# A change to a kernel

A Trainium2 kernel in raw Bass. Each change is traced through the code before it is run; then its result is given, and at the end why.

## The inputs

From the reference program:

~~~python
kernel_name = 'mk_xattn_seq_d4_seqx_r8_3a2d96'
~~~

The reference program's inputs, by name, type and shape:

~~~text
x: float32 [8, 100, 128]
ctx_1024: float32 [8, 1444, 128]
mask_Bx1xSxS2_bf0: bool [8, 1, 100, 1444]
L0_xattn_wq: float32 [128, 128]
L0_xattn_wk: float32 [128, 128]
L0_xattn_wv: float32 [128, 128]
L0_xattn_wo: float32 [128, 128]
L0_xattn_bo: float32 [128]
L0_xattn_gq: float32 [128]
L0_xattn_gkv: float32 [128]
L1_xattn_Wq: float32 [128, 128]
L1_xattn_bq: float32 [128]
L1_xattn_Wk: float32 [128, 128]
L1_xattn_bk: float32 [128]
L1_xattn_Wv: float32 [128, 128]
L1_xattn_bv: float32 [128]
L1_xattn_Wo: float32 [128, 128]
L1_xattn_bo: float32 [128]
L1_xattn_gamma: float32 [128]
L1_xattn_beta: float32 [128]
L2_xattn_Wq: float32 [128, 128]
L2_xattn_bq: float32 [128]
L2_xattn_Wk: float32 [128, 128]
L2_xattn_bk: float32 [128]
L2_xattn_Wv: float32 [128, 128]
L2_xattn_bv: float32 [128]
L2_xattn_W1: float32 [512, 128]
L2_xattn_b1: float32 [512]
L2_xattn_W2: float32 [128, 512]
L2_xattn_b2: float32 [128]
L2_xattn_ln_g: float32 [128]
L2_xattn_ln_b: float32 [128]
L3_xattn_Wq: float32 [128, 128]
L3_xattn_bq: float32 [128]
L3_xattn_Wk: float32 [128, 128]
L3_xattn_bk: float32 [128]
L3_xattn_Wv: float32 [128, 128]
L3_xattn_bv: float32 [128]
L3_xattn_ln_gamma: float32 [128]
L3_xattn_ln_beta: float32 [128]
~~~

## The kernel

This version passes the check below. Parts that the changes do not touch are left out, as marked.

~~~python
from contextlib import ExitStack
import numpy as np
import concourse.bass as bass
from concourse import mybir
F32 = mybir.dt.float32
F16 = mybir.dt.float16
BF16 = mybir.dt.bfloat16
U8 = mybir.dt.uint8
I32 = mybir.dt.int32
ALU = mybir.AluOpType
ACT = mybir.ActivationFunctionType
AX = mybir.AxisListType.X
B, S, D = 8, 100, 128
KEYS = 1444
H, DH = 16, 8
T, HT = 4, 4
QW = HT * S
FF = 512
NCH = 12
LONG = KEYS - (KEYS // NCH) * NCH
ROWS = [KEYS // NCH + (c < LONG) for c in range(NCH)]
COL = [sum(ROWS[:c]) for c in range(NCH + 1)]
SPANS = [(0, 4, ROWS[0]), (4, NCH, ROWS[4])]
GROUPS = [range(0, 4), range(4, 8), range(8, 12)]
# ... lines 25 to 31 left out
ROW = {n: i for i, n in enumerate(
    ["gq", "bo0", "bv1", "bo1", "g1", "b1", "bv2", "g2", "b2", "ff2", "bv3", "g3", "b3"])}
COLC = {n: i for i, n in enumerate(["gkv", "bk1", "bk2", "bk3", "bq2", "ffb0", "ffb1", "ffb2", "ffb3"])}
NG = [3, 3, 0, 3]
# ... lines 36 to 46 stand in the diff
ACC_AT = 3
class Unit:
    def __init__(self, layer, batch):
        self.L, self.batch = layer, batch
        self.par = batch % 2
        self.third = (B * (layer if layer < 2 else 2) + batch) % 3
    def rows_of(self, tile):
        return tile[:, self.batch, :]
def build(nc, ctx_in, ctxT_in, x_in, mask_in, w_qkv, w_o, w_1, w_2, rows_in, cols_in, bq_in, which_in, headmask_in, heads_in,
          ident_in, causal_in, out):
    with ExitStack() as es:
        def sb(name, shape, dt=F32):
            return es.enter_context(nc.sbuf_tensor(name, shape, dt))
# ... lines 60 to 66 left out
        wo = sb("wo", [128, 2, D])
        w1 = sb("w1", [128, FF])
        w2 = sb("w2", [128, FF // 128, D])
        rows = sb("rows", [S, len(ROW), D])
# ... lines 71 to 77 left out
        ident = sb("ident", [128, 128])
        ident16 = sb("ident16", [128, 128], F16)
        identb = sb("identb", [128, 128], BF16)
# ... lines 81 to 89 left out
        xall = sb("xall", [S, B, D])
        ssqx = sb("ssqx", [S, B])
        rinvx = sb("rinvx", [S, B])
        mask8 = sb("mask8", [S, KEYS], U8)
        maskb = sb("maskb", [S, KEYS], BF16)
# ... lines 95 to 101 left out
        ct = sb("ct", [128, 2, 2, KEYS], F16)
        kf = sb("kf", [128, KEYS])
# ... lines 104 to 110 stand in the diff
        qx = sb("qx", [PARTS + 1, 3, T, HT, S], F16)
        mx = sb("mx", [128, 2, T * QW], F16)
        mneg = sb("mneg", [S, H], F16)
        mrow = sb("mrow", [H, S], F16)
        probs = sb("probs", [128, PR, QW])
        osb = sb("osb", [128, QW])
        osum = sb("osum", [S, 2, H])
        oatt = sb("oatt", [S, 2, D])
        oT = sb("oT", [128, S])
        y = sb("y", [S, 2, D])
        squared = sb("squared", [S, 2, D])
        mv = sb("mv", [S, 2, 2])
# ... lines 123 to 129 stand in the diff
        v2 = sb("v2", [S, H, DH + 1])
        kbd2 = sb("kbd2", [128, H, S])
        sc2 = sb("sc2", [S, H, S])
        max2 = sb("max2", [S, H])
        pT2 = sb("pT2", [S, H, S])
        att2 = sb("att2", [S, D])
        aT2 = sb("aT2", [128, S])
        hT = sb("hT", [128, FF // 128, S])
        outsb = sb("outsb", [S, D])
# ... lines 139 to 142 left out
        G = NG
        one, no2 = [1, 1, 0, 1], [1, 1, 0, 0]
# ... lines 145 to 153 stand in the diff
            "sexp_ready": STEPS, "probs_ready": STEPS, "pv_done": STEPS,
            "acc_copied": one, "o_filled": one, "o_read": one, "o_normal": [0, 1, 0, 0], "oT_filled": no2,
            "oT_ready": no2, "wo_filled": no2, "wo_read": no2,
            "var_ready": [0, 1, 0, 1], "rstd_ready": [0, 1, 0, 1], "x_next": no2, "out_ready": [0, 0, 0, 1],
            "out_sent": [0, 0, 0, 16],
            "own_power": [1, 0, 0, 0], "squares_ready": [1, 0, 0, 0], "own_o": [1, 1, 0, 3], "own_y": [0, 1, 0, 0],
            "own_ln": [0, 4, 0, 4], "own_rinv": [1, 0, 0, 0],
        }
# ... lines 162 to 170 stand in the diff
        setup_names = ["const_in", "pool_ready", "ones_ready", "acc_zero", "wk_ready", "x_ready", "rest_ready", "x_power", "x_root", "setup",
                       "mask_in_all", "mask_counted", "flag_filled", "flag_ready"]
        sem = {name: es.enter_context(nc.semaphore(name)) for name in list(PER) + setup_names}
# ... lines 174 to 184 left out
        def at(name, u, k):
            return sem[name], max(B * sum(PER[name][:u.L]) + PER[name][u.L] * u.batch + k, 0)
        def groups():
            return [(list(g), COL[g[0]], COL[g[-1] + 1] - COL[g[0]], ROWS[g[0]]) for g in GROUPS]
# ... lines 189 to 195 left out
        def other_products(s, n, j):
            prep, top, post = s.prep, s.top, s.post
# ... lines 198 to 211 left out
            if s.att2 is not None:
                for use, name in (("cx2", "cx"), ("kqv2", "kqv"), ("s20", "s0"), ("pt20", "pt0"), ("s21", "s1"), ("pt21", "pt1"),
# ... lines 214 to 220 stand in the diff
                    if j == AT2_FF[name]:
                        uses.append((use, s.ff2))
            if n == FLAG_STAGE and j == NSTEP - 1:
# ... lines 224 to 237 stand in the diff
            while n <= last:
                run(stage_of(n, units), n)
# ... lines 240 to 249 left out
        def bank(use, u):
            return ring[SLOT[key(use, u)]]
# ... lines 252 to 262 left out
        UNITS = [Unit(layer, b) for layer in (0, 1, 3) for b in range(B)]
# ... lines 264 to 268 left out
        def _(sp):
# ... lines 270 to 274 left out
            def load(u):
                src = batch_of(ctx_in, u)
                sp.wait_ge(*at("ct_filled", u, 0))
# ... lines 278 to 281 left out
                             ).then_inc(sem["ctx_loaded"], 16)
            def load_transposed(u, before):
# ... lines 284 to 292 stand in the diff
                sp.wait_ge(*at("k_lo", u, g + 1))
                sp.wait_ge(*at(f"krep_in{g}", u, PER[f"krep_in{g}"][u.L] * -1))
                sp.dma_start(kept[u.par, :, :, c0:c0 + n], kp[:, :, c0:c0 + n]).then_inc(sem[f"k_kept{g}"], 16)
            def replicate(u, g, before, steps):
                _, c0, n, _ = groups()[g]
                sp.wait_ge(*at(f"k_kept{g}", u, 16))
                if before is not None:
                    sp.wait_ge(*at("sexp_ready", before, steps))
# ... lines 301 to 321 left out
                             ).then_inc(sem["out_sent"], 16)
# ... lines 323 to 334 left out
                                 ).then_inc(sem["mask_loaded"], 16)
# ... lines 336 to 367 left out
            sp.wait_ge(sem["out_sent"], 16 * B)
        @block.gpsimd
        def _(pool):
            def low_part(u, g, src, dst, reads, done):
                _, c0, n, _ = groups()[g]
# ... lines 373 to 375 left out
            def context(u, g, before):
                _, c0, n, _ = groups()[g]
# ... lines 378 to 380 left out
                pool.tensor_copy(ct[:, u.par, 0, c0:c0 + n], ctf[:, c0:c0 + n]).then_inc(sem["ct_high"], 1)
# ... lines 382 to 384 left out
            def root(u):
                k, names = (1, ("var2_ready", "rstd2_ready")) if u.L == 2 else (0, ("var_ready", "rstd_ready"))
                pool.wait_ge(*at(names[0], u, 1))
                pool.tensor_tensor(rstd[:, k:k + 1], vare[:, k:k + 1], half[0:S, 0:1], ALU.pow).then_inc(sem[names[1]], 1)
            def spread2(u):
                pool.wait_ge(*at("kqv2_read", u, 1))
# ... lines 391 to 399 stand in the diff
                    pool.wait_ge(*at("sexp_ready", before, NSTEP))
                pool.wait_ge(*at("q_parts", u, 1))
# ... lines 402 to 421 left out
            def stage(s, n):
# ... lines 423 to 425 left out
                if s.att2 is not None:
                    spread2(s.att2)
# ... lines 428 to 444 stand in the diff
                pool.memset(vx[:, i, :, :], 0.0).then_inc(sem["pool_ready"], 1)
                pool.wait_ge(sem["pool_ready"], 2 + 2 * i)
# ... lines 447 to 449 left out
            pool.memset(v2[:, :, DH:DH + 1], 1.0).then_inc(sem["pool_ready"], 1)
# ... lines 451 to 453 left out
        def grouped(run, out, w, x, **flags):
            for g in range(0, out.shape[0], 32):
                m = min(32, out.shape[0] - g)
                last = run(out[g:g + m], w[:, g:g + m], x, **flags)
            return last
        @block.tensor
        def _(pe):
# ... lines 461 to 465 left out
            def context(u, g):
# ... lines 467 to 469 left out
                chunks, c0, _, r = groups()[g]
                for c in chunks:
                    to = chunk(c)[0] - c0
                    last = pe.transpose(ps[:, to:to + r], nat[0:r, c, :], ident[0:r, 0:r])
                last.then_inc(sem["ct_filled"], 1)
            def keys(u, g):
# ... lines 476 to 479 left out
                _, c0, n, _ = groups()[g]
# ... lines 481 to 484 left out
            def vals(u, g):
# ... lines 486 to 488 left out
                for i, c in enumerate(groups()[g][0]):
                    c0, r = chunk(c)
                    for j, (w, p) in enumerate(((0, 0), (1, 0), (0, 1))):
# ... lines 492 to 509 stand in the diff
                pe.wait_ge(*at("xT_ready", u, 1))
                ps = begin("q", u)
# ... lines 512 to 517 left out
                last.then_inc(sem["q_filled"], 1)
# ... lines 519 to 524 left out
            def max_product(u, j, masks):
                c, t = tile_of(j)
                c0, r = chunk(c)
# ... lines 528 to 591 left out
            def output(u):
# ... lines 593 to 600 stand in the diff
                ps = begin("OT", u)
                grouped(pe.matmul, ps[:, 0:S], oatt[:, 0, :], ident[0:S, 0:S], start=True, stop=True).then_inc(sem["oT_filled"], 1)
            def project(u):
                pe.wait_ge(*at("oT_ready", u, 1))
# ... lines 605 to 615 stand in the diff
                    pe.matmul(ps[32 * t:32 * t + 32, S:2 * S], wq[:, 2, t, 0:32], cx2[:, 1, :], start=True, stop=True)
                grouped(pe.matmul, ps[0:S, 2 * S:2 * S + D], cx2[:, 0, :], wv[:, 2, :], start=True, stop=True
                        ).then_inc(sem["kqv2_filled"], 1)
            def scores2(u, t):
                if t == 0:
                    pe.wait_ge(*at("kbd2_ready", u, 1))
                ps = begin(f"s2{t}", u)
# ... lines 623 to 634 stand in the diff
                    pe.wait_ge(*at("pt2_read", u, T))
# ... lines 636 to 640 left out
                if t == T - 1:
                    last.then_inc(sem["o2_filled"], 1)
            def attention_back2(u):
                pe.wait_ge(*at("att2_ready", u, 1))
                ps = begin("at2", u)
                grouped(pe.matmul, ps[:, 0:S], att2[:, :], ident[0:S, 0:S], start=True, stop=True).then_inc(sem["at2_filled"], 1)
# ... lines 647 to 653 left out
            def feed_forward2(u):
                pe.wait_ge(*at("h2_read", u, FF // 128))
                ps = begin("w2", u)
                for j in range(FF // 128):
                    last = grouped(pe.matmul, ps[0:S, 0:D], hT[:, j, :], w2[:, j, :], start=(j == 0), stop=(j == FF // 128 - 1),
                                   skip_group_check=True)
                last.then_inc(sem["w2_filled"], 1)
            def layer2(s, j):
                if s.att2 is not None:
# ... lines 663 to 666 left out
                    for t in range(T):
                        if j == AT2[f"s{t}"]:
                            scores2(s.att2, t)
# ... lines 670 to 676 stand in the diff
                        attention_back2(s.ff2)
                    if j == AT2_FF["h"]:
# ... lines 679 to 686 left out
            def stage(s, n, masks=False):
                for j in range(NSTEP):
# ... lines 689 to 699 left out
                    for g in range(3):
                        if s.prep is not None and s.prep.L == 0 and j == AT[f"ct{g}"]:
                            context(s.prep, g)
# ... lines 703 to 709 stand in the diff
                        output(s.post)
                    if s.post is not None and s.post.L < 3 and j == AT["OT"]:
# ... lines 712 to 738 left out
        def _(act):
# ... lines 740 to 746 left out
            def keys(u, g, part):
                _, c0, n, _ = groups()[g]
# ... lines 749 to 753 left out
                dst, src = (kf[:, c0:c0 + n], kp[:, 0, c0:c0 + n])[part], bank(f"k{g}", u)[:, 0:n]
# ... lines 755 to 758 left out
            def vals(u, g):
                chunks, _, _, r = groups()[g]
# ... lines 761 to 763 left out
                a0, a1 = PAIRS * chunks[0], PAIRS * (chunks[-1] + 1)
# ... lines 765 to 786 stand in the diff
            def queries(u):
                act.wait_ge(*at("q_filled", u, 1))
                act.wait_ge(*at("q_parts", u, 0))
                act.copy(qh[:, :, :], bank("q", u)[0:PARTS, 0:T * S].rearrange("p (t s) -> p t s", t=T)).then_inc(sem["q_high"], 1)
            def maximum_rows(u):
                act.wait_ge(*at("mn_filled", u, 1))
                act.wait_ge(*at("mrow_in", u, 0))
                act.copy(mrow[:, :], bank("mn", u)[0:H, :].bitcast(F16)[:, 0:S]).then_inc(sem["mrow_ready"], 1)
            def exps(u, j):
# ... lines 796 to 798 left out
                act.activation(probs[0:r, j % PR, :], sexp[j % SR][0:r, 0:QW], ACT.Exp).then_inc(sem["probs_ready"], 1)
            def accumulated(u):
                act.wait_ge(*at("pv_done", u, STEPS[u.L]))
                act.copy(osb[:, :], acc[:, 0:QW]).then_inc(sem["acc_copied"], 1)
            def output_back(u):
                act.wait_ge(*at("oT_filled", u, 1))
                act.copy(oT[:, :], bank("OT", u)[:, 0:S]).then_inc(sem["oT_ready"], 1)
            def layer2(s, j):
                u = s.att2
                if u is not None:
                    if j == AT2["cx"]:
                        act.wait_ge(*at("cx2_filled", u, 1))
                        act.copy(cx2[:, 1, :], bank("cx2", u)[:, 0:S]).then_inc(sem["cx2_read"], 1)
                    if j == AT2["kqv"]:
                        act.wait_ge(*at("kqv2_filled", u, 1))
                        act.activation(k2[:, :], bank("kqv2", u)[:, 0:S], ACT.Identity, bias=cols[:, COLC["bk2"]:COLC["bk2"] + 1])
# ... lines 815 to 824 stand in the diff
                                     ).then_inc(sem["pt2_read"], 1)
                u = s.ff2
                if u is not None:
                    if j == AT2_FF["at"]:
                        act.wait_ge(*at("at2_filled", u, 1))
                        act.copy(aT2[:, :], bank("at2", u)[:, 0:S]).then_inc(sem["at2_read"], 1)
# ... lines 831 to 836 left out
            def stage(s, n):
                for j in range(NSTEP):
# ... lines 839 to 842 left out
                    for g in range(3):
# ... lines 844 to 848 left out
                        if s.prep is not None and s.prep.L == 1 and j == AT[f"mk{g}"]:
                            mask(s.prep, g)
                        if s.top is not None and j == AT[f"v{g}"]:
# ... lines 852 to 865 stand in the diff
                        act.activation(anymask[:, :], anymask[:, :], ACT.Copy, accum_out=maskcount[:, :]
# ... lines 867 to 869 left out
                    if n == FLAG_STAGE and j == NSTEP - 1:
                        act.wait_ge(sem["flag_filled"], 1)
                        act.copy(maskflag[:, :], bank("flag", None)[0:1, 0:1]).then_inc(sem["flag_ready"], 1)
            act.wait_ge(sem["const_in"], 16 * 15)
            pipeline(UNITS, stage)
        @block.vector
# ... lines 876 to 885 stand in the diff
                c0, c1, r = SPANS[part]
# ... lines 887 to 892 stand in the diff
            def queries(u):
                dve.wait_ge(*at("q_high", u, 1))
                dve.wait_ge(*at("q_spread", u, 0))
                dve.scalar_tensor_tensor(out=qs[:, :, :], in0=qh[:, :, :], scalar=headmask[:, HT:HT + 1],
                                         in1=bank("q", u)[0:PARTS, 0:T * S].rearrange("p (t s) -> p t s", t=T),
                                         op0=ALU.mult, op1=ALU.add).then_inc(sem["q_parts"], 1)
            def maximum(u, i):
# ... lines 900 to 902 left out
                src, dst = bank(f"smax{i}", u)[0:r, 0:QW], mx[0:r, u.par, QW * t:QW * t + QW]
# ... lines 904 to 908 left out
            def maxima(u, i):
# ... lines 910 to 1015 stand in the diff
                    for i in range(2):
                        if s.top is not None and j == AT[f"mt{i}"]:
# ... lines 1018 to 1048 left out
                              ).then_inc(sem["x_ready"], 1)
# ... lines 1050 to 1073 left out
    rows = np.stack([a[row[n]] for n in ROW])
# ... lines 1075 to 1101 left out
        args.append(nc.dram_tensor(f"in_{name}", value.shape, U8 if name == "mask" else F32, kind="ExternalInput").ap())
# ... lines 1103 to 1106 left out
~~~

## The check

Each version is built for the chip and then run in the instruction-level simulator with its race detector on. The run must end, and the outputs must be finite and agree with the reference within bounds. A version can fail by a data race, a semaphore race, a deadlock, NaN or inf, wrong values, a read of memory that it has not written, or a refusal by the build. The simulator fills memory that was never written with NaN and refuses most reads of bytes that still belong to an earlier tile.

## Change 1, to the kernel above

~~~diff
--- before.py
+++ after.py
@@ -36,11 +36,11 @@
 STEPS = [T * NCH, T * NCH, 0, T * NCH]
 EPS = [1e-6, 1e-5, 1e-5, 1e-6]
 NSTEP = NCH * T
-AT = {"ct0": 0, "ct1": 3, "ct2": 6, "O": 7, "k0": 9, "OT": 11, "k1": 12, "wo": 14, "k2": 15, "xT": 17, "q": 19,
-      "v0": 22, "v1": 24, "v2": 26, "mk0": 28, "mk1": 30, "mk2": 32, "mt0": 36, "mt1": 37, "mn": 41}
-AT2 = {"cx": 4, "kqv": 10, "s0": 16, "s1": 18, "s2": 20, "s3": 21, "max": 22, "exp": 28, "pt0": 30, "pt1": 32,
-       "pt2": 34, "pt3": 36, "o": 40, "scale": 45}
-AT2_FF = {"at": 1, "h": 8, "w2": 13}
+AT = {"ct0": 0, "ct1": 3, "ct2": 6, "O": 7, "k0": 9, "k1": 12, "OT": 13, "k2": 15, "wo": 16, "xT": 17, "q": 19,
+      "v0": 22, "v1": 24, "v2": 26, "mk0": 28, "mk1": 30, "mk2": 32, "scale": 30, "mt0": 36, "mt1": 37, "mn": 41}
+AT2 = {"cx": 4, "kqv": 7, "s0": 17, "s1": 19, "s2": 21, "s3": 23, "e0": 27, "e1": 28, "e2": 29, "e3": 30,
+       "pt0": 31, "pt1": 33, "pt2": 34, "pt3": 35, "o": 44}
+AT2_FF = {"out": 0, "scale": 13, "at": 18, "h": 23, "w2": 29}
 TOGETHER = 4
 VALUES_AT = [j // TOGETHER * TOGETHER + TOGETHER + SR - 1 for j in range(NSTEP)]
 LEAD = 13
@@ -104,7 +104,6 @@
         kp = sb("kp", [128, 2, KEYS], F16)
         krep = sb("krep", [PARTS + 1, 2, T, KEYS], F16)
         vx = sb("vx", [128, 2, NCH * PAIRS, VW])
-        xcur = sb("xcur", [S, D])
         xT = sb("xT", [128, S])
         qh = sb("qh", [PARTS, T, S], F16)
         qs = sb("qs", [PARTS, T, S], F16)
@@ -123,7 +122,6 @@
         vare = sb("vare", [S, 2])
         rstd = sb("rstd", [S, 2])
         xn = sb("xn", [S, 2, D])
-        x2 = sb("x2", [S, D])
         cx2 = sb("cx2", [128, 2, S])
         k2 = sb("k2", [128, S])
         q2 = sb("q2", [128, S])
@@ -145,9 +143,9 @@
         PER = {
             "ctx_loaded": [32, 16, 0, 16], "row_power": [1, 0, 0, 0], "ctx_normal": [1, 0, 0, 0],
             "ct_filled": [3, 0, 0, 0], "ct_read": [3, 0, 0, 0], "ct_high": G, "ct_low": G, "k_filled": G, "k_read": G, "k_lo": G,
-            "x_copied": one, "xT_filled": one, "xT_ready": one, "q_filled": one, "q_high": one,
+            "xT_filled": one, "xT_ready": one, "q_filled": one, "q_high": one,
             "q_parts": one, "q_spread": one, "v_filled": G, "v_ready": G,
-            "mask_loaded": [0, 16, 0, 0], "mask_copied": [0, 1, 0, 0], "mk_filled": [0, 3, 0, 0],
+            "mask_loaded": [0, 16, 0, 0], "mask_copied": [0, 3, 0, 0], "mk_filled": [0, 3, 0, 0],
             "mask_ready": [0, 3, 0, 0], "maskexp_in": [0, 32, 0, 0],
             "smax_ready": STEPS, "smax_used": STEPS, "mt_filled": [2, 2, 0, 2],
             "m_ready": [2, 2, 0, 2], "mn_filled": one, "mrow_ready": one, "mrow_in": [16, 16, 0, 16],
@@ -162,9 +160,9 @@
         for g in range(3):
             PER[f"krep_in{g}"] = [16 * 3 * bool(n) for n in NG]
             PER[f"k_kept{g}"] = [16 * bool(n) for n in NG]
-        for name, per in {"cx2_in": 32, "cx2_filled": 1, "cx2_read": 1, "kqv2_filled": 1, "kqv2_read": 1,
-                          "kbd2_ready": 1, "s2_filled": 4, "s2_read": 4, "max2_ready": 1, "less2_ready": 1,
-                          "exp2_ready": 1, "pt2_filled": 4, "pt2_read": 4, "o2_filled": 1, "o2_read": 1,
+        for name, per in {"cx2_in": 16, "cx2_filled": 1, "cx2_read": 1, "kqv2_filled": 1, "kqv2_read": 1,
+                          "kbd2_ready": 1, "s2_filled": 4, "s2_read": 4, "max2_ready": 4, "less2_ready": 4,
+                          "exp2_ready": 4, "pt2_filled": 4, "pt2_read": 4, "o2_filled": 1, "o2_read": 1,
                           "var2_ready": 1, "rstd2_ready": 1, "att2_ready": 1, "at2_filled": 1, "at2_read": 1,
                           "h2_filled": 1, "h2_read": 4, "w2_filled": 1, "w2_read": 1, "x2_next": 1, "own_2": 7}.items():
             PER[name] = [0, 0, per, 0]
@@ -214,7 +212,7 @@
                                   ("s22", "s2"), ("pt22", "pt2"), ("s23", "s3"), ("pt23", "pt3")):
                     if j == AT2[name]:
                         uses.append((use, s.att2))
-                if j == AT2["o"] - 1:
+                if j == AT2["o"]:
                     uses.append(("o2", s.att2))
             if s.ff2 is not None:
                 for use, name in (("at2", "at"), ("h2", "h"), ("w2", "w2")):
@@ -224,14 +222,14 @@
                 uses.append(("flag", None))
             return uses
         class Stage:
-            def __init__(self, load=None, prep=None, top=None, exp=None, post=None):
+            def __init__(self, ahead=None, load=None, prep=None, top=None, exp=None, post=None):
                 self.load, self.prep, self.top, self.exp, self.post = load, prep, top, exp, post
                 self.att2, self.ff2 = [Unit(2, u.batch) if u is not None and u.L == 3 else None
-                                       for u in (load, prep)]
+                                       for u in (ahead, load)]
         def stage_of(n, units):
             def unit(i):
                 return units[i] if 0 <= i < len(units) else None
-            return Stage(unit(n + 3), unit(n + 2), unit(n + 1), unit(n), unit(n - 1))
+            return Stage(unit(n + 4) if n >= 0 else None, unit(n + 3), unit(n + 2), unit(n + 1), unit(n), unit(n - 1))
         def pipeline(units, run, first=-3, last=None):
             n = first
             last = len(units) if last is None else last
@@ -284,9 +282,7 @@
                 sp.wait_ge(*at("ct_low", before, 3))
                 sp.dma_start(ctf[:, :], ctxT_in[u.batch]).then_inc(sem["ctx_loaded"], 16)
             def load2(u):
-                sp.wait_ge(*at("x_next", Unit(1, u.batch), 1))
                 sp.wait_ge(*at("kqv2_filled", u, 0))
-                sp.dma_start(x2[:, :], u.rows_of(xall)).then_inc(sem["cx2_in"], 16)
                 sp.dma_start(cx2[:, 0, :], ctxT_in[u.batch, :, 0:S]).then_inc(sem["cx2_in"], 16)
             def keep_keys(u, g):
                 _, c0, n, _ = groups()[g]
@@ -391,9 +387,10 @@
                 pool.tensor_tensor(kbd2[:, :, :], k2[:, :].unsqueeze(1).broadcast_to([128, H, S]),
                                    heads[:, :].unsqueeze(2).broadcast_to([128, H, S]), ALU.mult
                                    ).then_inc(sem["kbd2_ready"], 1)
-            def less_maximum(u):
-                pool.wait_ge(*at("max2_ready", u, 1))
-                pool.tensor_tensor(sc2[:, :, :], sc2[:, :, :], max2[:, :].unsqueeze(2).broadcast_to([S, H, S]), ALU.add
+            def less_maximum(u, t):
+                h = slice(HT * t, HT * t + HT)
+                pool.wait_ge(*at("max2_ready", u, t + 1))
+                pool.tensor_tensor(sc2[:, h, :], sc2[:, h, :], max2[:, h].unsqueeze(2).broadcast_to([S, HT, S]), ALU.add
                                    ).then_inc(sem["less2_ready"], 1)
             def spread(u, before):
                 if before is not None:
@@ -428,17 +425,21 @@
                 if s.prep is not None:
                     for g in range(3):
                         low_part(s.prep, g, kf, kp, "k_read", "k_lo")
-                if s.post is not None and s.post.L:
+                if s.ff2 is not None:
+                    root(s.ff2)
+                if s.post is not None and s.post.L == 3:
                     root(s.post)
                 if s.load is not None and s.load.L == 0:
                     squares(s.load)
                 if s.prep is not None:
                     spread(s.prep, s.post)
+                if s.post is not None and s.post.L == 1:
+                    root(s.post)
                 if s.load is not None and s.load.L == 0:
                     normalise(s.load)
                 if s.att2 is not None:
-                    less_maximum(s.att2)
-                    root(s.att2)
+                    for t in range(T):
+                        less_maximum(s.att2, t)
             pool.memset(half[:, :], -0.5).then_inc(sem["pool_ready"], 1)
             pipeline(UNITS, stage, last=-3)
             for i in range(2):
@@ -492,18 +493,22 @@
                         last = pe.matmul(ps[0:r, D * i:D * i + D], ct[:, u.par, p, c0:c0 + r], wv16[:, w, u.L, :],
                                          start=(j == 0), stop=(j == 2))
                 last.then_inc(sem["v_filled"], 1)
-            def mask(u, g):
-                if g == 0:
-                    pe.wait_ge(*at("mask_copied", u, 1))
+            def mask(u, g, masks):
+                pe.wait_ge(*at("mask_copied", u, g + 1))
                 ps = begin(f"mk{g}", u)
-                for i, c in enumerate(GROUPS[g]):
+                for i, c in enumerate(GROUPS[g] if masks else GROUPS[g][0:1]):
                     last = pe.transpose(ps[0:ROWS[c], :].bitcast(BF16)[:, S * i:S * i + S],
                                         maskb[:, COL[c]:COL[c] + ROWS[c]], identb[0:S, 0:S])
                 last.then_inc(sem["mk_filled"], 1)
             def inputs(u):
-                pe.wait_ge(*at("x_copied", u, 1))
+                if u is UNITS[0]:
+                    pe.wait_ge(sem["x_ready"], 1)
+                if u.L == 1:
+                    pe.wait_ge(*at("x_next", Unit(0, u.batch), 1))
+                if u.L == 3:
+                    pe.wait_ge(*at("x2_next", Unit(2, u.batch), 1))
                 ps = begin("xT", u)
-                grouped(pe.matmul, ps[:, 0:S], xcur[:, :], ident[0:S, 0:S], start=True, stop=True).then_inc(sem["xT_filled"], 1)
+                grouped(pe.matmul, ps[:, 0:S], u.rows_of(xall), ident[0:S, 0:S], start=True, stop=True).then_inc(sem["xT_filled"], 1)
             def queries(u):
                 if u is UNITS[0]:
                     pe.wait_ge(sem["rest_ready"], 1)
@@ -593,8 +598,7 @@
                 pe.wait_ge(*at("acc_copied", u, 1))
                 ps = begin("O", u)
                 for t in range(T):
-                    last = grouped(pe.matmul, ps[0:S, 128 * t:128 * t + 128], osb[:, S * t:S * t + S], ident[:, :], start=True,
-                                   stop=True)
+                    last = pe.transpose(ps[0:S, 128 * t:128 * t + 128], osb[:, S * t:S * t + S], ident[:, :])
                 last.then_inc(sem["o_filled"], 1)
             def output_back(u):
                 pe.wait_ge(*at("o_normal" if u.L else "o_read", u, 1))
@@ -605,11 +609,12 @@
                 ps = begin("wo", u)
                 grouped(pe.matmul, ps[0:S, 0:D], oT[:, :], wo[:, u.L, :], start=True, stop=True).then_inc(sem["wo_filled"], 1)
             def context_input2(u):
-                pe.wait_ge(*at("cx2_in", u, 32))
+                pe.wait_ge(*at("x_next", Unit(1, u.batch), 1))
                 ps = begin("cx2", u)
-                grouped(pe.matmul, ps[:, 0:S], x2[:, :], ident[0:S, 0:S], start=True, stop=True).then_inc(sem["cx2_filled"], 1)
+                grouped(pe.matmul, ps[:, 0:S], u.rows_of(xall), ident[0:S, 0:S], start=True, stop=True).then_inc(sem["cx2_filled"], 1)
             def keys_queries_values2(u):
                 pe.wait_ge(*at("cx2_read", u, 1))
+                pe.wait_ge(*at("cx2_in", u, 16))
                 ps = begin("kqv2", u)
                 grouped(pe.matmul, ps[:, 0:S], wk[:, 2, :], cx2[:, 0, :], start=True, stop=True)
                 for t in range(T):
@@ -623,12 +628,10 @@
                 grouped(pe.matmul, ps[0:S, 0:QW], q2[:, :], kbd2[:, HT * t:HT * t + HT, :].rearrange("p h s -> p (h s)"),
                         start=True, stop=True).then_inc(sem["s2_filled"], 1)
             def transposed2(u, t):
-                if t == 0:
-                    pe.wait_ge(*at("exp2_ready", u, 1))
+                pe.wait_ge(*at("exp2_ready", u, t + 1))
                 ps = begin(f"pt2{t}", u)
                 for h in range(HT):
-                    last = grouped(pe.matmul, ps[0:S, S * h:S * h + S], sc2[:, HT * t + h, :], ident[0:S, 0:S], start=True,
-                                   stop=True)
+                    last = pe.transpose(ps[0:S, S * h:S * h + S], sc2[:, HT * t + h, :], ident[0:S, 0:S])
                 last.then_inc(sem["pt2_filled"], 1)
             def values2(u, t):
                 if t == 0:
@@ -670,7 +673,7 @@
                         if j == AT2[f"pt{t}"]:
                             transposed2(s.att2, t)
                     for t in range(T):
-                        if j == AT2["o"] - 1 + t // 2:
+                        if j == AT2["o"] + t:
                             values2(s.att2, t)
                 if s.ff2 is not None:
                     if j == AT2_FF["at"]:
@@ -703,7 +706,7 @@
                         if s.prep is not None and j == AT[f"k{g}"]:
                             keys(s.prep, g)
                         if s.prep is not None and s.prep.L == 1 and j == AT[f"mk{g}"]:
-                            mask(s.prep, g)
+                            mask(s.prep, g, masks)
                         if s.top is not None and j == AT[f"v{g}"]:
                             vals(s.top, g)
                     if s.post is not None and j == AT["O"]:
@@ -765,22 +768,16 @@
                 act.copy(vx[0:r, u.par, a0:a1, :].rearrange("p a (f e) -> p a f e", f=2)[:, :, :, 0:DH],
                          bank(f"v{g}", u)[0:r, 0:2 * DH * (a1 - a0)].rearrange("p (a f d) -> p a f d", f=2, d=DH)
                          ).then_inc(sem["v_ready"], 1)
-            def mask_bytes(u):
-                act.wait_ge(*at("mask_loaded", u, 16))
-                act.copy(maskb[:, :], mask8[:, :]).then_inc(sem["mask_copied"], 1)
+            def mask_bytes(u, g):
+                _, c0, n, _ = groups()[g]
+                if g == 0:
+                    act.wait_ge(*at("mask_loaded", u, 16))
+                act.copy(maskb[:, c0:c0 + n], mask8[:, c0:c0 + n]).then_inc(sem["mask_copied"], 1)
             def mask(u, g):
                 c0, r = GROUPS[g][0], ROWS[GROUPS[g][0]]
                 act.wait_ge(*at("mk_filled", u, g + 1))
                 act.copy(maskmax[0:r, u.par, c0:c0 + 4, :], bank(f"mk{g}", u)[0:r, :].bitcast(BF16)[:, 0:4 * S].rearrange(
                     "p (c s) -> p c s", c=4)).then_inc(sem["mask_ready"], 1)
-            def input_copy(u):
-                if u is UNITS[0]:
-                    act.wait_ge(sem["x_ready"], 1)
-                if u.L:
-                    act.wait_ge(*(at("x_next", Unit(0, u.batch), 1) if u.L == 1 else
-                                  at("x2_next", Unit(2, u.batch), 1)))
-                act.copy(xcur[:, :], u.rows_of(xall)
-                         ).then_inc(sem["x_copied"], 1)
             def inputs(u):
                 act.wait_ge(*at("xT_filled", u, 1))
                 act.copy(xT[:, :], bank("xT", u)[:, 0:S]).then_inc(sem["xT_ready"], 1)
@@ -815,10 +812,11 @@
                         act.activation(q2[:, :], bank("kqv2", u)[:, S:2 * S], ACT.Identity, bias=bq2[:, :])
                         act.copy(v2[:, :, 0:DH], bank("kqv2", u)[0:S, 2 * S:2 * S + D].rearrange("s (h d) -> s h d", d=DH)
                                  ).then_inc(sem["kqv2_read"], 1)
-                    if j == AT2["exp"]:
-                        act.wait_ge(*at("less2_ready", u, 1))
-                        act.activation(sc2[:, :, :], sc2[:, :, :], ACT.Exp).then_inc(sem["exp2_ready"], 1)
                     for t in range(T):
+                        if j == AT2[f"e{t}"]:
+                            h = slice(HT * t, HT * t + HT)
+                            act.wait_ge(*at("less2_ready", u, t + 1))
+                            act.activation(sc2[:, h, :], sc2[:, h, :], ACT.Exp).then_inc(sem["exp2_ready"], 1)
                         if j == AT2[f"pt{t}"]:
                             act.wait_ge(*at("pt2_filled", u, t + 1))
                             act.copy(pT2[:, HT * t:HT * t + HT, :].rearrange("p h s -> p (h s)"), bank(f"pt2{t}", u)[0:S, 0:QW]
@@ -852,14 +850,13 @@
                             vals(s.top, g)
                     if s.post is not None and s.post.L < 3 and j == AT["OT"]:
                         output_back(s.post)
-                    if s.prep is not None and j == AT["xT"] - 3:
-                        input_copy(s.prep)
                     if s.prep is not None and j == AT["xT"]:
                         inputs(s.prep)
                     if s.prep is not None and j == AT["q"]:
                         queries(s.prep)
-                    if s.prep is not None and s.prep.L == 1 and j == AT["mk0"] - 3:
-                        mask_bytes(s.prep)
+                    for g in range(3):
+                        if s.prep is not None and s.prep.L == 1 and j == AT[f"mk{g}"] - 4:
+                            mask_bytes(s.prep, g)
                     layer2(s, j)
                     if n == FLAG_STAGE - 1 and j == AT["v2"] + 1:
                         act.wait_ge(sem["mask_in_all"], 16)
@@ -876,10 +873,12 @@
         def _(dve):
             counted = {}
             def own(name, u, op):
-                counted[name] = counted.get(name, 0) + 1
-                assert counted[name] <= PER[name][u.L]
+                k = (name, u.L, u.batch)
+                counted[k] = counted.get(k, 0) + 1
+                assert counted[k] <= PER[name][u.L]
                 op.then_inc(sem[name], 1)
-                dve.wait_ge(*at(name, u, counted[name]))
+            def settled(name, u):
+                dve.wait_ge(*at(name, u, counted[name, u.L, u.batch]))
             def power(u, part):
                 if part == 0:
                     dve.wait_ge(*at("squares_ready", u, 1))
@@ -887,6 +886,7 @@
                 op = dve.tensor_reduce(ssq[0:r, c0:c1], sq[0:r, c0:c1, :], AX, ALU.add)
                 if part == 1:
                     own("own_power", u, op)
+                    settled("own_power", u)
                     for c0, c1, r in SPANS:
                         op = dve.tensor_scalar(ssq[0:r, c0:c1], ssq[0:r, c0:c1], 1.0 / D, EPS[0], ALU.mult, ALU.add)
                     op.then_inc(sem["row_power"], 1)
@@ -910,106 +910,142 @@
                 dve.wait_ge(*at("mt_filled", u, i + 1))
                 dve.tensor_reduce(mneg[:, 8 * i:8 * i + 8], bank(f"mt{i}", u)[0:S, :].bitcast(F16).rearrange(
                     "s (h n) -> s h n", h=8)[:, :, 0:chunk(0)[1]], AX, ALU.max, negate=True).then_inc(sem["m_ready"], 1)
-            def centre(u, src):
+            def centre(u, src, ready, part):
                 k, own_name, done = (1, "own_2", "var2_ready") if u.L == 2 else (0, "own_ln", "var_ready")
-                own(own_name, u, dve.tensor_reduce(mv[:, k, 0:1], src, AX, ALU.add))
-                own(own_name, u, dve.scalar_tensor_tensor(out=xn[:, k, :], in0=mv[:, k, 0:1].broadcast_to([S, D]),
-                                                          scalar=-1.0 / D, in1=src, op0=ALU.mult, op1=ALU.add))
-                own(own_name, u, dve.tensor_tensor_reduce(squared[:, k, :], xn[:, k, :], xn[:, k, :], 1.0, 0.0, ALU.mult,
-                                                          ALU.add, mv[:, k, 1:2]))
-                dve.tensor_scalar(vare[:, k:k + 1], mv[:, k, 1:2], 1.0 / D, EPS[u.L], ALU.mult, ALU.add
-                                  ).then_inc(sem[done], 1)
-            def scale(u, dst, done):
+                settled(ready if part == 0 else own_name, u)
+                if part == 0:
+                    own(own_name, u, dve.tensor_reduce(mv[:, k, 0:1], src, AX, ALU.add))
+                if part == 1:
+                    own(own_name, u, dve.scalar_tensor_tensor(out=xn[:, k, :], in0=mv[:, k, 0:1].broadcast_to([S, D]),
+                                                              scalar=-1.0 / D, in1=src, op0=ALU.mult, op1=ALU.add))
+                if part == 2:
+                    own(own_name, u, dve.tensor_tensor_reduce(squared[:, k, :], xn[:, k, :], xn[:, k, :], 1.0, 0.0, ALU.mult,
+                                                              ALU.add, mv[:, k, 1:2]))
+                if part == 3:
+                    dve.tensor_scalar(vare[:, k:k + 1], mv[:, k, 1:2], 1.0 / D, EPS[u.L], ALU.mult, ALU.add
+                                      ).then_inc(sem[done], 1)
+            def scale(u, dst, done, part):
                 k, own_name, ready = (1, "own_2", "rstd2_ready") if u.L == 2 else (0, "own_ln", "rstd_ready")
-                dve.wait_ge(*at(ready, u, 1))
-                own(own_name, u, dve.scalar_tensor_tensor(out=xn[:, k, :], in0=xn[:, k, :], scalar=rstd[:, k:k + 1],
-                                                          in1=rows[:, ROW[f"g{u.L}"], :], op0=ALU.mult, op1=ALU.mult))
-                dve.tensor_tensor(dst, xn[:, k, :], rows[:, ROW[f"b{u.L}"], :], ALU.add).then_inc(sem[done], 1)
+                if part == 0:
+                    dve.wait_ge(*at(ready, u, 1))
+                    own(own_name, u, dve.scalar_tensor_tensor(out=xn[:, k, :], in0=xn[:, k, :], scalar=rstd[:, k:k + 1],
+                                                              in1=rows[:, ROW[f"g{u.L}"], :], op0=ALU.mult, op1=ALU.mult))
+                if part == 1:
+                    settled(own_name, u)
+                    dve.tensor_tensor(dst, xn[:, k, :], rows[:, ROW[f"b{u.L}"], :], ALU.add).then_inc(sem[done], 1)
             def residual(u):
                 return u.rows_of(xall)
-            def output(u):
-                dve.wait_ge(*at("o_filled", u, 1))
+            def output(u, part):
                 o = bank("O", u)[0:S, :].rearrange("s (a f q v) -> s f a q v", a=2, f=2, q=4)
                 sums = osum[:, 0, :].rearrange("s (a q f) -> s f a q", a=2, q=4)
                 to = oatt[:, 0, :].rearrange("s (a q f d) -> s f a q d", a=2, q=4, f=2)
-                for f in range(2):
-                    op = dve.reciprocal(sums[:, f], o[:, f, :, :, (DH + 1) * f + DH])
-                own("own_o", u, op)
-                for f in range(2):
-                    op = dve.tensor_tensor(to[:, f], o[:, f, :, :, (DH + 1) * f:(DH + 1) * f + DH],
-                                           sums[:, f].unsqueeze(3).broadcast_to([S, 2, 4, DH]), ALU.mult)
-                op.then_inc(sem["o_read"], 1)
-                if u.L == 0:
-                    return
-                dve.wait_ge(*at("o_read", u, 1))
-                bv = rows[:, ROW[f"bv{u.L}"], :]
-                if u.L == 1:
-                    dve.tensor_tensor(oatt[:, 0, :], oatt[:, 0, :], bv, ALU.add).then_inc(sem["o_normal"], 1)
-                    return
-                own("own_o", u, dve.tensor_tensor(y[:, 0, :], oatt[:, 0, :], bv, ALU.add))
-                own("own_o", u, dve.tensor_tensor(y[:, 0, :], y[:, 0, :], residual(u), ALU.add))
-                centre(u, y[:, 0, :])
-            def projected(u):
-                dve.wait_ge(*at("wo_filled", u, 1))
-                dve.tensor_tensor(y[:, 0, :], bank("wo", u)[0:S, 0:D], rows[:, ROW[f"bo{u.L}"], :], ALU.add
-                                  ).then_inc(sem["wo_read"], 1)
-                dve.wait_ge(*at("wo_read", u, 1))
-                if u.L == 0:
+                if part == 0:
+                    dve.wait_ge(*at("o_filled", u, 1))
+                    for f in range(2):
+                        op = dve.reciprocal(sums[:, f], o[:, f, :, :, (DH + 1) * f + DH])
+                    own("own_o", u, op)
+                if part == 1:
+                    settled("own_o", u)
+                    for f in range(2):
+                        op = dve.tensor_tensor(to[:, f], o[:, f, :, :, (DH + 1) * f:(DH + 1) * f + DH],
+                                               sums[:, f].unsqueeze(3).broadcast_to([S, 2, 4, DH]), ALU.mult)
+                    op.then_inc(sem["o_read"], 1)
+                if part == 2 and u.L == 1:
+                    dve.wait_ge(*at("o_read", u, 1))
+                    dve.tensor_tensor(oatt[:, 0, :], oatt[:, 0, :], rows[:, ROW["bv1"], :], ALU.add).then_inc(sem["o_normal"], 1)
+                if part == 2 and u.L == 3:
+                    dve.wait_ge(*at("o_read", u, 1))
+                    own("own_o", u, dve.tensor_tensor(y[:, 0, :], oatt[:, 0, :], rows[:, ROW["bv3"], :], ALU.add))
+                if part == 3 and u.L == 3:
+                    settled("own_o", u)
+                    own("own_o", u, dve.tensor_tensor(y[:, 0, :], y[:, 0, :], residual(u), ALU.add))
+            def projected(u, part):
+                if part == 0:
+                    dve.wait_ge(*at("wo_filled", u, 1))
+                    dve.tensor_tensor(y[:, 0, :], bank("wo", u)[0:S, 0:D], rows[:, ROW[f"bo{u.L}"], :], ALU.add
+                                      ).then_inc(sem["wo_read"], 1)
+                if part == 1 and u.L == 0:
+                    dve.wait_ge(*at("wo_read", u, 1))
                     dve.tensor_tensor(residual(u), y[:, 0, :], residual(u), ALU.add).then_inc(sem["x_next"], 1)
-                    return
-                own("own_y", u, dve.tensor_tensor(y[:, 0, :], y[:, 0, :], residual(u), ALU.add))
-                centre(u, y[:, 0, :])
+                if part == 1 and u.L == 1:
+                    dve.wait_ge(*at("wo_read", u, 1))
+                    own("own_y", u, dve.tensor_tensor(y[:, 0, :], y[:, 0, :], residual(u), ALU.add))
             def causal2(u, t):
                 dve.wait_ge(*at("s2_filled", u, t + 1))
                 dve.tensor_tensor(sc2[:, HT * t:HT * t + HT, :], bank(f"s2{t}", u)[0:S, 0:QW].rearrange("p (h s) -> p h s", h=HT),
                                   causal[:, :].unsqueeze(1).broadcast_to([S, HT, S]), ALU.add).then_inc(sem["s2_read"], 1)
-            def output2(u):
-                dve.wait_ge(*at("o2_filled", u, 1))
+            def maximum2(u, t):
+                dve.wait_ge(*at("s2_read", u, t + 1))
+                dve.tensor_reduce(max2[:, HT * t:HT * t + HT], sc2[:, HT * t:HT * t + HT, :], AX, ALU.max, negate=True
+                                  ).then_inc(sem["max2_ready"], 1)
+            def output2(u, part):
                 o = bank("o2", u)[0:S, 0:(DH + 1) * H].rearrange("s (h e) -> s h e", h=H)
-                own("own_2", u, dve.reciprocal(osum[:, 1, :].unsqueeze(2), o[:, :, DH:DH + 1]))
-                dve.tensor_tensor(oatt[:, 1, :].rearrange("s (h d) -> s h d", h=H), o[:, :, 0:DH],
-                                  osum[:, 1, :].unsqueeze(2).broadcast_to([S, H, DH]), ALU.mult).then_inc(sem["o2_read"], 1)
-                dve.wait_ge(*at("o2_read", u, 1))
-                own("own_2", u, dve.tensor_tensor(y[:, 1, :], oatt[:, 1, :], rows[:, ROW["bv2"], :], ALU.add))
-                own("own_2", u, dve.tensor_tensor(y[:, 1, :], y[:, 1, :], residual(u), ALU.add))
-                centre(u, y[:, 1, :])
-            def feed_forward2(u):
-                dve.wait_ge(*at("w2_filled", u, 1))
-                dve.tensor_tensor(y[:, 1, :], bank("w2", u)[0:S, 0:D], rows[:, ROW["ff2"], :], ALU.add
-                                  ).then_inc(sem["w2_read"], 1)
-                dve.wait_ge(*at("w2_read", u, 1))
-                dve.tensor_tensor(residual(u), y[:, 1, :], att2[:, :], ALU.add).then_inc(sem["x2_next"], 1)
+                if part == 0:
+                    dve.wait_ge(*at("o2_filled", u, 1))
+                    own("own_2", u, dve.reciprocal(osum[:, 1, :].unsqueeze(2), o[:, :, DH:DH + 1]))
+                if part == 1:
+                    settled("own_2", u)
+                    dve.tensor_tensor(oatt[:, 1, :].rearrange("s (h d) -> s h d", h=H), o[:, :, 0:DH],
+                                      osum[:, 1, :].unsqueeze(2).broadcast_to([S, H, DH]), ALU.mult).then_inc(sem["o2_read"], 1)
+                if part == 2:
+                    dve.wait_ge(*at("o2_read", u, 1))
+                    own("own_2", u, dve.tensor_tensor(y[:, 1, :], oatt[:, 1, :], rows[:, ROW["bv2"], :], ALU.add))
+                if part == 3:
+                    settled("own_2", u)
+                    own("own_2", u, dve.tensor_tensor(y[:, 1, :], y[:, 1, :], residual(u), ALU.add))
+            def feed_forward2(u, part):
+                if part == 0:
+                    dve.wait_ge(*at("w2_filled", u, 1))
+                    dve.tensor_tensor(y[:, 1, :], bank("w2", u)[0:S, 0:D], rows[:, ROW["ff2"], :], ALU.add
+                                      ).then_inc(sem["w2_read"], 1)
+                if part == 1:
+                    dve.wait_ge(*at("w2_read", u, 1))
+                    dve.tensor_tensor(residual(u), y[:, 1, :], att2[:, :], ALU.add).then_inc(sem["x2_next"], 1)
             def layer2(s, j):
-                if s.att2 is not None:
+                u = s.att2
+                if u is not None:
                     for t in range(T):
                         if j == AT2[f"s{t}"]:
-                            causal2(s.att2, t)
-                    if j == AT2["max"]:
-                        dve.wait_ge(*at("s2_read", s.att2, T))
-                        dve.tensor_reduce(max2[:, :], sc2[:, :, :], AX, ALU.max, negate=True).then_inc(sem["max2_ready"], 1)
-                    if j == AT2["o"] + 1:
-                        output2(s.att2)
-                    if j == AT2["scale"]:
-                        scale(s.att2, att2[:, :], "att2_ready")
-                if s.ff2 is not None and j == AT2_FF["w2"] + 1:
-                    feed_forward2(s.ff2)
+                            causal2(u, t)
+                        if j == AT2[f"s{t}"] + 1:
+                            maximum2(u, t)
+                u = s.ff2
+                if u is not None:
+                    for part in range(4):
+                        if j == AT2_FF["out"] + part:
+                            output2(u, part)
+                        if j == AT2_FF["out"] + 4 + part:
+                            centre(u, y[:, 1, :], "own_2", part)
+                    for part in range(2):
+                        if j == AT2_FF["scale"] + part:
+                            scale(u, att2[:, :], "att2_ready", part)
+                        if j == AT2_FF["w2"] + 1 + part:
+                            feed_forward2(u, part)
             def stage(s, n):
-                counted.clear()
                 for j in range(NSTEP):
                     m = max_tile(s, j)
                     if m is not None:
                         maximum(*m)
-                    if s.post is not None and j == AT["O"] + 1:
-                        output(s.post)
-                    if s.post is not None and s.post.L < 3 and j == AT["wo"] + 1:
-                        projected(s.post)
+                    u = s.post
+                    if u is not None:
+                        for part in range(4):
+                            if j == AT["O"] + 1 + part:
+                                output(u, part)
+                            if u.L == 3 and j == AT["O"] + 5 + part:
+                                centre(u, y[:, 0, :], "own_o", part)
+                            if u.L == 1 and j == AT["wo"] + 3 + part:
+                                centre(u, y[:, 0, :], "own_y", part)
+                        for part in range(2):
+                            if u.L < 3 and j == AT["wo"] + 1 + part:
+                                projected(u, part)
+                            if u.L == 1 and j == AT["scale"] + part:
+                                scale(u, residual(u), "x_next", part)
+                            if u.L == 3 and j == AT["scale"] + part:
+                                if part == 1:
+                                    dve.wait_ge(*at("out_sent", u, 0))
+                                scale(u, outsb[:, :], "out_ready", part)
                     if s.prep is not None and j == AT["q"]:
                         queries(s.prep)
-                    if s.post is not None and s.post.L == 1 and j == AT["q"] + 3:
-                        scale(s.post, residual(s.post), "x_next")
-                    if s.post is not None and s.post.L == 3 and j == AT["q"] + 3:
-                        dve.wait_ge(*at("out_sent", s.post, 0))
-                        scale(s.post, outsb[:, :], "out_ready")
                     for part in range(2):
                         if s.load is not None and s.load.L == 0 and j == AT["v2"] + 3 + 3 * part:
                             power(s.load, part)
~~~

### Trace

1. Hunks in order.
 - AT, AT2 and AT2_FF are re-timed. `o` moves to 44, and `out` and `e0`..`e3` are new.
 - `xcur` and `x2` go, and with them `x_copied`.
 - `mask_copied` becomes 3 per unit, `cx2_in` 16, and `max2_ready`, `less2_ready` and `exp2_ready` 4.
 - The ring entry `o2` is listed at `AT2["o"]`. Stage gains `ahead`.
 - `load2` loses one DMA. Pool's `less_maximum` is cut per t, and the `root` calls move.
 - PE: mask transposes depend on `masks`; `inputs` and `context_input2` read `xall`; `output` and `transposed2` use transpose; `values2` runs one t per step.
 - ACT: three mask copies and four exps. DVE: `own` is split into `own` and `settled`, and its functions are cut into parts.

2. Own counts. `centre` parts 0, 1, 2 and `scale` part 0 give `own_ln` 3 + 1 = 4, equal to PER 4. `own_2` gets a reciprocal, two adds, three from centre and one from scale: 7. `own_o` is 1, 1, 3 and `own_y` 1. The key is (name, layer, batch), so a stage boundary does not reset it. For L = 3, batch 0, `own_ln` starts at 8*4 = 32 and part 1 of centre waits 33. Each dependent part waits first, by `settled` or by a wait on the count its producer raised: for `own_ln`, centre part 3 waits count 3, scale part 1 count 4. The Trainium skill's Vector page warns that the drain does not protect a same-engine read after write; these waits still cover the reads. `y` with residual is read after `settled("own_o")`, and for L1 after `wo_read`.

3. Stages. Unit(3, b) has index 16 + b. It is `ahead` at n = 12 + b, `load` at 13 + b, `prep` at 14 + b. Batch 0: attention at 12, feed-forward at 13, `inputs` at 14 step 17. `x2_next` comes at stage 13 step 31. `x_next` of Unit(1, 0) comes when index 8 is post, stage 9, step 31, before stage 12. Batch 7: attention at 19, feed-forward at 20, prep at 21. The guard `n >= 0` drops no L3 unit.

4. Direct reads of `xall` by PE. Layer 0: does every batch have its data? UNITS[0] waits `x_ready` 1, and later PE instructions follow that wait in its stream. L1 waits `x_next` of layer 0, L3 waits `x2_next`. Can the residual be overwritten while PE reads it? For L0 the write follows `wo_filled` of that unit, and the unit's xT matmul is earlier on PE, where matmuls complete in program order. For L2, `x2_next` is written after `w2_filled`, later than the cx2 matmul. This closes.

5. `cx2[:, 0]` has one DMA of 16, waited with `cx2_in` 16 before the key product. Batch b waits 16b + 16. The DMA for b + 1 waits `kqv2_filled` for b, so two are not in flight together. The call site of `load2` is left out.

6. `sc2` slices. DVE writes t, counts `s2_read` t + 1; `maximum2` waits it; Pool waits `max2_ready` t + 1; ACT waits `less2_ready` t + 1; PE waits `exp2_ready` t + 1. Batch 3, t = 2: every value is 4*3 + 3 = 15. Next batch's `causal2` waits `s2_filled`, which PE raises after the previous batch's transposes, so the overwrite is ordered. `v2` and `pT2`: `values2` ends at step 47 and the next `kqv2_filled` follows it on PE.

7. Transposes. `osb[:, S*t:...]` is [128, 100] with ident [128, 128], output [100, 128] fp32 in one bank; `sc2[:, h, :]` is [100, 100] with `ident[0:S, 0:S]`. Four outputs end at column 512 and 400. The dtypes match and the output has 4-byte elements, so the 2-byte pairing warning does not apply. Nothing accumulates in those banks.

8. Mask. `mask_copied` 3 per unit; group g waits g + 1 and its columns are exactly `c0:c0 + n`. With `masks` false PE transposes only the first chunk, while ACT still copies `0:4*S` of the bank. What do the other 300 bf16 columns hold? They span fp32 columns 50 to 199, bytes left by earlier users such as the smax products (400 columns). Seen as bf16 they may be NaN patterns. They land in `maskmax`. Whether the run without masks reads that tile lies in omitted lines; the `masks` argument of `max_product` points to its being skipped there. This stays a risk, not a finding.

9. Pool order against DVE. DVE step 13 waits `rstd2_ready`; Pool does three `low_part` calls first, the last needing k2 from PE step 15. Can PE reach step 15? It needs smax14, smax15 and k2. DVE did maximum 13 before the wait, and PE and ACT need nothing later from DVE up to there, given three or more ring slots. ACT then sets `k_read`, Pool sets `rstd2`, DVE goes on. `root(post)` for L1 comes after `spread`, whose `q_parts` is at DVE step 19, and scale waits at 30. `var_ready` for L1 comes at step 22. This closes. For L3, `var_ready` at 15 precedes `q_parts` at 19.

10. Bank `o2`. It begins at PE step 44, is filled at 47, and is read by DVE at steps 0 and 1 of the next stage, where `ff2` is the same Unit(2, b) and `bank` uses the same key. Release is `o2_read` in part 1, after maximum 1. A bank handed out by pure rotation would return to `o2` within that span if the ring has five slots or fewer, and would then block. The construction of `SLOT` and of `begin` is left out, so whether it rotates blindly cannot be settled here. The entry listed at `AT2["o"]` agrees with the `begin` at t = 0.

11. `att2`, `aT2`, `hT`: the scale of the next batch at step 13 of the next stage follows `w2_filled`, which needed PE's earlier reads of them; DVE's own earlier read of `att2` is covered by `settled` in that scale. `xn[:, 1]` and `mv[:, 1]` belong to layer 2 alone. `outsb` is written after `out_sent` of earlier units.

12. Weighing. The printed counts, orders and operands close. Open are the long hold of `o2`, which would be a deadlock under blind rotation, and the stale mask columns. The riskiest new access is PE's direct read of `xall`, closed by the `x_next` and `x2_next` waits. The forecast is a pass, with deadlock as the chief alternative.

Verdict before the run: it passes the check (chance of passing: 60 in 100).

### Result

The version produced NaN or inf.

~~~text
NonfiniteError: ring3 has 78 nan elements, 0.16115702479338842%
~~~

## Trying a fix

Step 8 of the trace found it: 78 NaN at 0.16115702479338842% means 48400 elements, the `ROWS[0]` = 121 rows by 400 bf16 columns that ACT's `mask` reads of `ring3`, three quarters of them stale behind `GROUPS[g][0:1]`. The repair must write every column ACT reads.

~~~diff
--- before.py
+++ after.py
@@ -494,8 +494,8 @@
                                          start=(j == 0), stop=(j == 2))
                 last.then_inc(sem["v_filled"], 1)
-            def mask(u, g, masks):
+            def mask(u, g):
                 pe.wait_ge(*at("mask_copied", u, g + 1))
                 ps = begin(f"mk{g}", u)
-                for i, c in enumerate(GROUPS[g] if masks else GROUPS[g][0:1]):
+                for i, c in enumerate(GROUPS[g]):
                     last = pe.transpose(ps[0:ROWS[c], :].bitcast(BF16)[:, S * i:S * i + S],
                                         maskb[:, COL[c]:COL[c] + ROWS[c]], identb[0:S, 0:S])
@@ -707,5 +707,5 @@
                             keys(s.prep, g)
                         if s.prep is not None and s.prep.L == 1 and j == AT[f"mk{g}"]:
-                            mask(s.prep, g, masks)
+                            mask(s.prep, g)
                         if s.top is not None and j == AT[f"v{g}"]:
                             vals(s.top, g)
~~~

Four transposes of 100 bf16 columns now fill all 400 columns that ACT copies, from mask bytes converted in the same group, which `mask_copied` g + 1 covers. Semaphore counts and bank order stay as they were. The three-part mask copy is kept. The remaining risk is a fault in later stages that the NaN stopped the run from reaching, chiefly the long hold of `o2` or a left-out wait; that is judged less likely than a pass. Chance of passing: 77 in 100.

The patched version deadlocked.

~~~text
DeadlockException: Deadlock detected!
simulate(): machine quiescent with 58 timeline(s) still parked — deadlock:
  core 0 I-1311: parked on SemWait { wait: SyncWait { sync_type: semaphore, id: 162, ant_name: Some("kqv2_read"), wait_mode: sem_ge_imm, wait_value: Some(2), wait_reg: None }, receive_overhead_ns: 35 }
  core 0 I-1313: parked on DeviceAcquire { device: Engine { engine: Pool, component: WAIT_STAGE }, role: OTHER, parts: DeviceParts { mask: 65535, mode: 0 } }
  core 0 I-1315: parked on DeviceAcquire { device: Engine { engine: Pool, component: WAIT_STAGE }, role: OTHER, parts: DeviceParts { mask: 65535, mode: 0 } }
  core 0 I-1317: parked on DeviceAcquire { device: Engine { engine: Pool, component: WAIT_STAGE }, role: OTHER, parts: DeviceParts { mask: 65535, mode: 0 } }
[cut]
~~~

### A second try, on top of the first

The first fault is gone: `ring3` raises no NaN, and a deadlock it hid shows. The message, cut at [cut], parks Pool's `spread2` of batch 1 on `kqv2_read` 2, so stage 13 never finishes ACT step 7. Trace step 10 named the likely reason. `o2` begins at step 44; smax of 45, 46, 47, 0 and 1 follow. DVE raises `o2_read` only after `maximum` of step 1, so in a rotating ring of four or five banks PE waits for `o2` while DVE waits for PE. The `"o": 44` line, with `output2` moved to the next stage by `"out": 0`, set it off. `o2` must be begun later; step 47 gives it the span that `O` holds safely. Likewise DVE step 13 awaits `root(s.ff2)` behind `low_part` of step 15; `root` moves first.

~~~diff
--- before.py
+++ after.py
@@ -40,5 +40,5 @@
       "v0": 22, "v1": 24, "v2": 26, "mk0": 28, "mk1": 30, "mk2": 32, "scale": 30, "mt0": 36, "mt1": 37, "mn": 41}
 AT2 = {"cx": 4, "kqv": 7, "s0": 17, "s1": 19, "s2": 21, "s3": 23, "e0": 27, "e1": 28, "e2": 29, "e3": 30,
-       "pt0": 31, "pt1": 33, "pt2": 34, "pt3": 35, "o": 44}
+       "pt0": 31, "pt1": 33, "pt2": 34, "pt3": 35, "o": 47}
 AT2_FF = {"out": 0, "scale": 13, "at": 18, "h": 23, "w2": 29}
 TOGETHER = 4
@@ -423,9 +423,9 @@
                 if s.att2 is not None:
                     spread2(s.att2)
+                if s.ff2 is not None:
+                    root(s.ff2)
                 if s.prep is not None:
                     for g in range(3):
                         low_part(s.prep, g, kf, kp, "k_read", "k_lo")
-                if s.ff2 is not None:
-                    root(s.ff2)
                 if s.post is not None and s.post.L == 3:
                     root(s.post)
@@ -674,5 +674,5 @@
                             transposed2(s.att2, t)
                     for t in range(T):
-                        if j == AT2["o"] + t:
+                        if j == AT2["o"]:
                             values2(s.att2, t)
                 if s.ff2 is not None:
~~~

`o2` now begins at PE step 47 and is released at DVE step 1, two steps on, as `O` is from 7 to 9 in stages that already ran. `root(s.ff2)` needs only DVE step 7, before any key product of its stage. No count changes. The risk is the left-out ring order and SP call sites: if `load2` is issued too late there, the same semaphore would still park. A pass is the likelier outcome. Chance of passing: 72 in 100.

The patched version passed the check.

The run confirms that the three hunks together end the deadlock; it was not on a chip. That `o2` was the block remains a guess at the left-out ring. The `root(s.ff2)` move cannot have ended this park: `s.ff2` is first set at stage 13, and there `root(s.ff2)` stands behind the parked `spread2` in both orders. Whether a later stage needs that move is not shown. "must be begun later" is too strong: an earlier `o2_read` could also shorten the hold. Given up are one `values2` per step, the earlier start, and, from the first try, the shorter transposes without masks.

## Why change 1 failed

The rule that decides the first fault comes from the message: a float operand that ACT's copy reads may not contain NaN, whatever later becomes of the result. Before the change PE transposed all four chunks in either case, so every column that ACT copies had been written. On a chip the stale bytes would reach `maskmax` silently. Whether they do harm depends on omitted lines, so it is unclear.

The runs showed a second fault, a deadlock. Its rule is that in a ring handed out in turn, the release of a bank may not stand, in its reader's program order, behind work that needs that same bank again. That `o2` broke this rule is likely and not shown outright. Before the change `o2` began at step 39 and `output2` read it at step 41 of the same stage, and the whole `output2` ran there, so the hold was two steps. The change made it five, from step 44 to step 1 of the next stage.

The trace in hindsight. Step 8 found the fault and then let it go: "This stays a risk, not a finding." It tied the verdict to whether `maskmax` is read later. That question was not needed, because ACT's copy is itself a read of the bank and runs whether or not masks exist. Where the step wrote "may be NaN patterns", 18150 low halves of fp32 words made them nearly certain.

Step 12 ranked deadlock over `o2` as the chief alternative. The first failing run stopped too early to settle it. After the mask repair the run did deadlock, and the patched version, with `o2` begun three steps later, passed. That makes step 10 likely right, though the ring's construction is left out. Step 10 had the arithmetic: smax of steps 45, 46, 47, 0 and 1 come between the begin and the release. With two open points, one of them a read, in printed lines, of columns that the new path no longer writes, a pass was not the better forecast.

To carry over. When a change makes a producer write less of a PSUM bank on one path, compare its columns with what every unchanged reader still reads, in the reader's dtype. Stale fp32 products viewed as bf16 contain NaN patterns, so the read itself can fail the check even if its result is never used. When a change lengthens the hold of a bank in a shared ring, count the begins between its begin and its release, and compare that count with the number of banks in the ring.
